# A change to a kernel

A Trainium2 kernel in raw Bass. Each change is traced through the code before it is run; then its result is given, and at the end why.

## The inputs

From the reference program:

~~~python
kernel_name = 'mk_sandwich_d2_jaxref_r4_2e6fb7'
~~~

The reference program's inputs, by name, type and shape:

~~~text
L0_attn_x: float32 [8, 1024, 256]
L0_attn_W_attn: float32 [256, 768]
L0_attn_b_attn: float32 [768]
L0_attn_W_proj: float32 [256, 256]
L0_attn_b_proj: float32 [256]
L0_ffn_w_router: float32 [256]
L0_ffn_W_qkv: float32 [768, 256]
L0_ffn_W_out: float32 [256, 256]
L0_ffn_g1: float32 [256]
L0_ffn_g2: float32 [256]
L0_ffn_W1: float32 [682, 256]
L0_ffn_W2: float32 [682, 256]
L0_ffn_W3: float32 [256, 682]
L1_attn_Wq: float32 [256, 256]
L1_attn_bq: float32 [256]
L1_attn_Wk: float32 [256, 256]
L1_attn_bk: float32 [256]
L1_attn_Wv: float32 [256, 256]
L1_attn_bv: float32 [256]
L1_attn_Wo: float32 [256, 256]
L1_attn_bo: float32 [256]
L1_attn_sample_idx: int32 [35]
L1_ffn_ln_gamma: float32 [256]
L1_ffn_ln_beta: float32 [256]
L1_ffn_fc1_q: int32 [256, 1024]
L1_ffn_fc1_scales: float32 [2, 1024]
L1_ffn_fc1_bias: float32 [1024]
L1_ffn_fc2_q: int32 [1024, 256]
L1_ffn_fc2_scales: float32 [8, 256]
L1_ffn_fc2_bias: float32 [256]
~~~

## The kernel

This version passes the check below. Parts that the changes do not touch are left out, as marked.

~~~python
import math
from contextlib import ExitStack
import numpy as np
import concourse.bass as bass
from concourse import mybir
F32 = mybir.dt.float32
BF16 = mybir.dt.bfloat16
I32 = mybir.dt.int32
U32 = mybir.dt.uint32
ALU = mybir.AluOpType
ACT = mybir.ActivationFunctionType
AX = mybir.AxisListType
P = 128
B, T, C = 8, 1024, 256
NT = T // P
KC = C // P
H = 16
D = C // H
HC = H // KC
BANK = 512
NHALF = T // BANK
# ... lines 22 to 27 left out
HU = H * S
MT = 5
MR = HU // MT
# ... lines 31 to 34 left out
NEG = -1e30
# ... lines 36 to 38 left out
class Memory:
# ... lines 40 to 48 left out
    def sb(self, name, shape, dt=F32):
        return self.stack.enter_context(self.nc.sbuf_tensor(name, shape, dt))
    def sem(self, name):
        s = self.stack.enter_context(self.nc.semaphore(name))
        self.sems.append(s)
        return s
# ... lines 55 to 61 left out
        self.nc.all_engine_barrier()
def spread(ap, axis, n):
    ap = ap.unsqueeze(axis)
    shape = list(ap.shape)
    shape[axis] = n
    return ap.to_broadcast(shape)
def over_partitions(row, n=P):
    return row.partition_broadcast(n)
def setup_attention(nc, io, w, ps, mem):
    with Memory(nc) as m:
        loaded = m.sem("loaded")
        x_loaded = m.sem("x_loaded")
        made = m.sem("made")
        zeroed = m.sem("zeroed")
        turned = m.sem("turned")
        cols = m.sem("cols")
        rows = m.sem("rows")
        wqkv_raw = mem["pt"][:, 0, :, :].rearrange("p h n -> p (h n)")[:, 0:KC * 3 * C]\
            .rearrange("p (k n) -> p k n", k=KC)
        brow = mem["yt"][0:1, 0, 0:2 * C]
        brot = mem["yt"][0:1, 1, 0:2 * C]
        ropec = m.sb("ropec", [P, H * D // 2])
        ropes = m.sb("ropes", [P, H * D // 2])
        one = m.sb("one", [1, 1])
        t0 = m.sb("t0", [P, H * D // 2])
# ... lines 87 to 90 left out
        iota_i = m.sb("iota_i", [P, T], I32)
# ... lines 92 to 101 left out
        with nc.Block() as block:
# ... lines 103 to 110 left out
            def _(g):
# ... lines 112 to 115 left out
                nc.gpsimd.iota(iota_i[:, :], pattern=[[1, T]], base=0, channel_multiplier=0)
                nc.gpsimd.iota(iota_c[:, :], pattern=[[P, NT]], base=0, channel_multiplier=1)
                g.wait_ge(made, 3)
                nc.gpsimd.affine_select(out=w["ident"][:, :], in_=w["ident"][:, :], compare_op=ALU.not_equal,
                                        fill=1.0, base=0, pattern=[[-1, P]], channel_multiplier=1)
                nc.gpsimd.affine_select(out=w["bdmask"][:, :, :], in_=w["bdmask"][:, :, :], compare_op=ALU.is_ge,
                                        fill=0.0, base=0, pattern=[[-D, HC], [0, S1]],
                                        channel_multiplier=1).then_inc(made, 1)
                g.wait_ge(made, 4)
                nc.gpsimd.affine_select(out=w["bdmask"][:, :, :], in_=w["bdmask"][:, :, :], compare_op=ALU.is_ge,
                                        fill=0.0, base=D - 1, pattern=[[D, HC], [0, S1]],
                                        channel_multiplier=-1).then_inc(made, 1)
                g.wait_ge(zeroed, 1)
                nc.gpsimd.affine_select(out=w["mask_qk"][:, :], in_=w["zeros16"][:, :], compare_op=ALU.is_ge,
                                        fill=NEG, base=0, pattern=[[-1, P]], channel_multiplier=1)
                nc.gpsimd.affine_select(out=w["mask_kq"][:, :], in_=w["zeros16"][:, :], compare_op=ALU.is_ge,
# ... lines 132 to 143 stand in the diff
                v.wait_ge(loaded, 16 * len(loads))
                for src, dst, n in [(wqkv_raw[:, k, :], w["wqkv"][:, k, :], P) for k in range(KC)] \
                        + [(brow[:, :], brot[:, :], 1)]:
                    for qk in range(2):
                        a = src[:, qk * C:(qk + 1) * C].rearrange("p (n two) -> p n two", two=2)
                        o = dst[:, qk * C:(qk + 1) * C].rearrange("p (n two) -> p n two", two=2)
                        for into, x, y, op in ((0, 0, 1, ALU.subtract), (1, 1, 0, ALU.add)):
                            nc.vector.tensor_tensor(t0[0:n, :], a[:, :, x], ropec[0:n, :], ALU.mult)
                            nc.vector.tensor_tensor(t1[0:n, :], a[:, :, y], ropes[0:n, :], ALU.mult)
                            nc.vector.drain()
                            nc.vector.tensor_tensor(o[:, :, into], t0[0:n, :], t1[0:n, :], op)
                            nc.vector.drain()
# ... lines 156 to 179 left out
def setup_rest_and_top_tokens(nc, io, w, ps):
    with Memory(nc) as m:
        loaded = m.sem("loaded2")
        q_loaded = m.sem("q_loaded")
        padded = m.sem("padded")
        flipped = m.sem("flipped")
        flipped_out = m.sem("flipped_out")
        unpacked = m.sem("unpacked")
        scaled = m.sem("scaled")
        sc_full = m.sem("sc_full")
        sc_ready = m.sem("sc_ready")
        sc_out = m.sem("sc_out")
        sc_in = m.sem("sc_in")
        idx_ready = m.sem("idx_ready")
        idx_out = m.sem("idx_out")
# ... lines 195 to 200 left out
        s8 = m.sb("s8", [B, T])
# ... lines 202 to 241 left out
        with nc.Block() as block:
# ... lines 243 to 267 left out
            def _(v):
# ... lines 269 to 274 left out
                for n in range(ROUNDS_C):
                    t8 = slice(8 * n, 8 * n + 8)
                    nc.vector.max(top[:, t8], s8[:, :])
                    nc.vector.drain()
                    nc.vector.max_index(idx[:, t8], top[:, t8], s8[:, :])
                    nc.vector.drain()
                    if n < ROUNDS_C - 1:
                        nc.vector.match_replace(s8[:, :], top[:, t8], s8[:, :], -3e38)
                        nc.vector.drain()
# ... lines 284 to 294 left out
                nc.vector.drain()
# ... lines 296 to 309 left out
            def _(a):
                a.wait_ge(padded, 1)
                for n, (_, dst, k, r) in enumerate(pieces):
                    a.wait_ge(flipped, n + 1)
                    nc.scalar.copy(dst, ps[0:k, n % 4, 0:r]).then_inc(flipped_out, 1)
        m.clear()
TABLES = {
# ... lines 317 to 319 left out
    "iota_row": ([P, T], F32), "iota_col": ([P, NT], F32),
# ... lines 321 to 340 left out
PARTS = 3
Q_PARTS = (0, 0, 0, 1, 1, 2)
K_PARTS = (0, 1, 2, 0, 1, 0)
ROWS = len(Q_PARTS) * D
ROWS_M = ROWS + PARTS
SET_CHUNK = SETS // KC
MU = [(hh, i, n, min(BANK, (i + 1) * P - n * BANK))
      for hh in range(HS) for i in range(NT) for n in range(NHALF) if (i + 1) * P > n * BANK]
# ... lines 349 to 352 left out
def steps_of_turn(tail, attention, head):
    if not attention:
        order = []
        if tail:
# ... lines 357 to 360 left out
            order += [(kind, j) for kind in ("a_norm", "x1_stat", "xn1", "score") for j in range(NT)] + [("store",)]
# ... lines 362 to 401 left out
            put(19 + t, *[("a_norm", j) for j in tiles[2 * t:2 * t + 2]])
# ... lines 403 to 415 left out
    for t in range(SETS * n_eu + 1):
        rest = beside.get(t, [])
# ... lines 418 to 428 left out
def layer_stats(nc, stats, mv, tile, j):
    nc.vector.bn_stats(stats[:, j, :], tile)
    nc.vector.drain()
# ... lines 432 to 436 left out
def rstd_and_shift(nc, moments, rstd, shift, w, tmp, ready, count):
# ... lines 438 to 440 left out
    nc.gpsimd.tensor_tensor(rstd, tmp, w["mhalf"][:, 0:NT], ALU.pow).then_inc(ready, 1)
    nc.gpsimd.wait_ge(ready, count + 3)
    return nc.gpsimd.tensor_tensor(shift, shift, rstd, ALU.mult)
def attention_loop(nc, io, w, ps):
    with Memory(nc) as m:
        mem = {
            "x": m.sb("x", [P, NT, C]),
            "hstats": m.sb("hstats", [P, NT, 6]), "hmv": m.sb("hmv", [P, NT, 2]),
            "hrstd": m.sb("hrstd", [P, NT]), "htmp": m.sb("htmp", [P, NT]), "hshift": m.sb("hshift", [P, NT]),
            "xnt": m.sb("xnt", [P, KC, T]),
            "qk": m.sb("qk", [P, 2, T]),
            "part": m.sb("part", [P, 2, PARTS, T], BF16),
            "sq": m.sb("sq", [P, H, T], BF16),
            "sk": m.sb("sk", [P, H, T], BF16),
# ... lines 455 to 459 left out
            "pt": m.sb("pt", [P, 3, HS, BANK]),
            "yt": m.sb("yt", [P, SETS, T]),
            "rs": m.sb("rs", [P, 2, H]),
            "att": m.sb("att", [P, NT, C]),
# ... lines 464 to 471 left out
        e = {n: m.sem("a_" + n) for n in names}
        e["bank_filled"] = [m.sem(f"a_bank_filled{n}") for n in range(len(RING))]
        e["bank_taken"] = [m.sem(f"a_bank_taken{n}") for n in range(len(RING))]
        e["parts_out"] = [m.sem(f"a_parts_out{n}") for n in range(2 * KC)]
        e["stack_in"] = [m.sem(f"a_stack_in{n}") for n in range(KC)]
        e["nm_in"] = [m.sem(f"a_nm_in{s}") for s in range(SETS + 1)]
# ... lines 478 to 480 left out
        attention_turn(nc, io, w, ps, mem, e, 0, tail=False, attention=True, head=True)
# ... lines 482 to 487 left out
        attention_turn(nc, io, w, ps, mem, e, B, tail=True, attention=False, head=False)
        m.clear()
def attention_turn(nc, io, w, ps, mem, e, b, tail, attention, head):
# ... lines 491 to 494 left out
    x, xnt, qk, part, sq, sk, val = (mem[n] for n in ("x", "xnt", "qk", "part", "sq", "sk", "val"))
    mx, nm, nmr, nmp, pt, yt = (mem[n] for n in ("mx", "nm", "nmr", "nmp", "pt", "yt"))
    att, ynt, xr, sc = (mem[n] for n in ("att", "ynt", "xr", "sc"))
    R = HS * NT
# ... lines 499 to 503 left out
    with nc.Block() as block:
# ... lines 505 to 549 left out
        def _(g):
            for step in order:
# ... lines 552 to 556 left out
                elif kind == "a_norm" and step[1] == 0:
                    g.wait_ge(e["a_stat"], 1)
                    rstd_and_shift(nc, mem["tmv"], mem["trstd"][:, :], mem["tshift"][:, :], w, mem["ttmp"][:, :],
                                   e["tail_step"], 0).then_inc(e["a_rstd"], 1)
                    g.wait_ge(e["xr_in"], 16)
                    for j in range(NT):
                        g.wait_ge(e["a_norm"], j + 1)
# ... lines 564 to 570 left out
        def _(v):
            for step in order:
# ... lines 573 to 575 left out
                if kind == "max":
                    s, n_unit = a
                    hh, i, half, n = MU[n_unit]
# ... lines 579 to 581 left out
                elif kind == "rows":
                    nc.vector.drain()
# ... lines 584 to 589 left out
                    nc.vector.drain()
                    nc.vector.tensor_copy(nmp[:, 0, :], nmr[:, :])
                    nc.vector.drain()
                    nc.vector.tensor_tensor(nmr[:, :], nmr[:, :], nmp[:, 0, :], ALU.subtract)
                    nc.vector.drain()
                    nc.vector.tensor_copy(nmp[:, 1, :], nmr[:, :])
                    nc.vector.drain()
                    nc.vector.tensor_tensor(nmp[:, 2, :], nmr[:, :], nmp[:, 1, :], ALU.subtract)\
                        .then_inc(e["nmp_ready"], 1)
                elif kind == "parts":
# ... lines 600 to 606 left out
                    nc.vector.drain()
                    nc.vector.tensor_tensor(qk[:, r, half], qk[:, r, half], part[:, r, 0, half], ALU.subtract)
                    nc.vector.drain()
                    nc.vector.tensor_copy(part[:, r, 1, half], qk[:, r, half])
                    nc.vector.drain()
# ... lines 612 to 620 left out
                elif kind == "t1":
# ... lines 622 to 625 left out
                    nc.vector.drain()
# ... lines 627 to 629 left out
                elif kind == "proj":
# ... lines 631 to 634 left out
                    nc.vector.drain()
# ... lines 636 to 644 left out
                elif kind == "score":
# ... lines 646 to 649 left out
                    if j == NT - 1:
                        nc.vector.drain()
                        nc.vector.tensor_copy(w["scores"][:, bass.ds(b - 1, 1), :], spread(sc[:, :], 1, 1))
        @block.tensor
        def _(pe):
            for step in order:
# ... lines 656 to 661 left out
                if kind == "max":
                    s, n_unit = a
                    hh, i, half, n = MU[n_unit]
# ... lines 665 to 765 left out
        def _(act):
            for step in order:
# ... lines 768 to 781 left out
                elif kind == "y_out":
# ... lines 783 to 787 left out
                    nc.scalar.copy(yt[:, s, half * BANK:(half + 1) * BANK], ps[:, 6, :]).then_inc(e["yt_ready"], 1)
# ... lines 789 to 793 left out
                elif kind == "a_norm":
                    j, = a
                    act.wait_ge(e["a_rstd"], 1)
                    nc.scalar.activation(att[:, j, :], att[:, j, :], ACT.Identity, scale=mem["trstd"][:, j:j + 1],
                                         bias=mem["tshift"][:, j:j + 1]).then_inc(e["a_norm"], 1)
# ... lines 799 to 841 left out
    order += [("pt", 1), ("put", 0), ("o",), ("put", 1), ("ot",), ("xs",)] + [("a_norm", j) for j in tiles]
# ... lines 843 to 847 left out
def mod_loop(nc, io, w, ps):
    with Memory(nc) as m:
        mem = {
            "xm": m.sb("xm", [P, NT, C]), "idxb": m.sb("idxb", [P, CAP]),
            "oh": m.sb("oh", [P, NT, CAP]),
            "xs": m.sb("xs", [P, C]), "hn": m.sb("hn", [P, C]), "hnt": m.sb("hnt", [P, KC, P]),
            "qt": m.sb("cqt", [P, KC, P]),
            "kbd": m.sb("kbd", [P, KC, HC, P]),
# ... lines 856 to 863 left out
            "oht": m.sb("oht", [CAP, T]),
            "stats": m.sb("cstats", [P, NT, 6]), "mv": m.sb("cmv", [P, NT, 2]),
            "vtmp": m.sb("cvtmp", [P, NT]), "rstd": m.sb("crstd", [P, NT]),
            "xnt": m.sb("cxnt", [P, KC, T]), "xst": m.sb("xst", [P, KC, S]), "ks": m.sb("ks", [P, KC, S1]),
# ... lines 868 to 874 left out
        e = {n: m.sem("c_" + n) for n in names}
        e["pair_filled"] = [m.sem(f"c_pair_filled{n}") for n in range(SLOTS)]
        e["pair_taken"] = [m.sem(f"c_pair_taken{n}") for n in range(SLOTS)]
        with nc.Block() as block:
            @block.sync
            def _(sp):
                sp.dma_start(mem["idxb"][:, :], over_partitions(io["top_tokens"][0, :])).then_inc(e["first_in"], 16)
# ... lines 882 to 885 left out
        mod_turn(nc, io, w, ps, mem, e, 0, pick=True, block_out=False, post=False, next_pick=True, next_post=False)
        m.clear()
        mod_turn(nc, io, w, ps, mem, e, 1, pick=True, block_out=True, post=False, next_pick=True, next_post=True)
# ... lines 889 to 894 left out
        mod_turn(nc, io, w, ps, mem, e, B, pick=False, block_out=True, post=True, next_pick=False, next_post=True)
# ... lines 896 to 899 left out
def mod_turn(nc, io, w, ps, mem, e, b, pick, block_out, post, next_pick, next_post):
# ... lines 901 to 904 left out
     delta, x, xn, idxc, oht, stats, mv, vtmp, rstd, xnt, xst, ks, ksbd, q, qtt, mm) = (mem[n] for n in """xm idxb oh xs
# ... lines 906 to 920 left out
    with nc.Block() as block:
        @block.sync
        def _(sp):
            if next_pick:
                until_filled(sp, "xs")
                sp.dma_start(idxb[:, :], over_partitions(io["top_tokens"][b + 1, :])).then_inc(e["next_in"], 16)
                sp.dma_start(xm[:, :, :], rows("xn1", b + 1)).then_inc(e["next_in"], 16)
            if post:
# ... lines 929 to 931 left out
                sp.dma_start(rows("xn2", b - 2), xn[:, :, :]).then_inc(e["xn2_stored"], 16)
                until_filled(sp, "xt", NHALF - 1)
                until_filled(sp, "xst")
            if next_post:
# ... lines 936 to 941 left out
                sp.dma_start(xn[:, :, :], rows("xn1", b - 1)).then_inc(e["next_in"], 16)
# ... lines 943 to 952 left out
        def _(g):
            for step in order:
# ... lines 955 to 971 left out
                elif kind == "a_norm" and a[0] == 0:
                    g.wait_ge(e["a_stat"], 1)
                    rstd_of(nc, mv[:, :, 1], rstd[:, :], w, NT, EPS_LN, e["pool_step"], vtmp[:, :], 1)\
                        .then_inc(e["a_rstd"], 1)
                elif kind == "x2_stat":
                    j, = a
                    g.wait_ge(e["a_norm"], j + 1)
# ... lines 979 to 985 left out
        def _(v):
            for step in order:
# ... lines 988 to 996 left out
                elif kind == "xs":
# ... lines 998 to 1001 left out
                    nc.vector.drain()
# ... lines 1003 to 1023 left out
                elif kind == "less":
                    nc.vector.drain()
# ... lines 1026 to 1038 left out
                elif kind == "xa":
# ... lines 1040 to 1042 left out
                    nc.vector.drain()
# ... lines 1044 to 1055 left out
                elif kind == "ff":
# ... lines 1057 to 1060 left out
                    nc.vector.drain()
# ... lines 1062 to 1066 left out
                elif kind == "put":
# ... lines 1068 to 1073 left out
                    nc.vector.drain()
                    for j in range(4 * n, 4 * n + 4):
                        nc.vector.bn_stats(stats[:, j, :], xn[:, j, :])
                    nc.vector.drain()
# ... lines 1078 to 1081 left out
                elif kind == "a_norm":
                    j, = a
                    v.wait_ge(e["a_rstd"], 1)
                    nc.vector.tensor_scalar(xn[:, j, :], xn[:, j, :], mv[:, j, 0:1], rstd[:, j:j + 1],
                                            ALU.subtract, ALU.mult).then_inc(e["a_norm"], 1)
# ... lines 1087 to 1092 left out
                elif kind == "xn2":
                    j, = a
                    v.wait_ge(e["x2_rstd"], 1)
                    nc.vector.tensor_scalar(xn[:, j, :], x[:, j, :], mv[:, j, 0:1], rstd[:, j:j + 1],
                                            ALU.subtract, ALU.mult).then_inc(e["xn2_ready"], 1)
# ... lines 1098 to 1101 left out
                elif kind == "ks":
# ... lines 1103 to 1107 left out
                    nc.vector.drain()
                    nc.vector.reduce_sum(ks[:, :, S:S1], ks[:, :, 0:S], AX.X)
                    nc.vector.drain()
                    nc.vector.tensor_scalar(ks[:, :, S:S1], ks[:, :, S:S1], 1.0 / S, None, ALU.mult)
                    nc.vector.drain()
# ... lines 1113 to 1121 left out
                elif kind == "ms":
# ... lines 1123 to 1126 left out
                    nc.vector.drain()
                    nc.vector.tensor_tensor(mm[:, j, :, :], mm[:, j, :, :], of_heads[:, :, :, S],
                                            ALU.subtract).then_inc(taken[slot], 1)
                elif kind == "measure":
                    nc.vector.drain()
# ... lines 1132 to 1134 left out
        def _(pe):
# ... lines 1136 to 1145 left out
            for step in order:
# ... lines 1147 to 1154 left out
                if kind == "xs":
                    for j in range(NT):
                        pe.wait_ge(e["oh_ready"], j + 1)
                        last = nc.tensor.matmul(one[:, 0:C], oh[:, j, :], xm[:, j, :],
# ... lines 1159 to 1182 left out
                elif kind == "pt":
# ... lines 1184 to 1187 left out
                elif kind == "o":
                    until_taken(pe, "pt", 0)
                    until_taken(pe, "pt", 1)
                    for h in range(H):
                        last = nc.tensor.matmul(one[:, h * D:(h + 1) * D], pt[:, h, :], val[:, h * D:(h + 1) * D],
# ... lines 1193 to 1217 left out
                elif kind == "put":
                    n, = a
                    pe.wait_ge(e["oht_ready"], 1)
                    for t in range(4):
                        j = 4 * n + t
                        last = nc.tensor.matmul(both[:, t // 2, t % 2 * C:(t % 2 + 1) * C],
                                                oht[:, j * P:(j + 1) * P], delta[:, :], start=True, stop=True)
                elif kind == "xt":
                    n, = a
                    pe.wait_ge(e["xn2_ready"], 4 * (n + 1))
                    last = turn_tiles(xn, n, both)
                elif kind == "xst":
                    for k in range(KC):
                        for j in range(NT):
                            last = nc.tensor.matmul(one[:, k * S:(k + 1) * S], xn[:, j, k * P:(k + 1) * P],
# ... lines 1233 to 1239 left out
                elif kind == "q":
                    n, = a
                    until_taken(pe, "xt", n)
                    for t in range(4):
                        j = 4 * n + t
                        for k in range(KC):
                            last = nc.tensor.matmul(both[:, t // 2, t % 2 * C:(t % 2 + 1) * C],
                                                    xnt[:, k, j * P:(j + 1) * P], w["ps_wq"][:, k, :],
# ... lines 1248 to 1261 left out
        def _(act):
            chunks = {"hnt": hnt, "q_t": qt, "ot": ot, "hnt2": hnt2}
            for step in order:
# ... lines 1265 to 1269 left out
                if kind in chunks:
                    act.wait_ge(filled[slot], uses + 1)
                    nc.scalar.copy(chunks[kind][:, :, :], one[:, 0:C].rearrange("p (k t) -> p k t", k=KC))\
                        .then_inc(taken[slot], 1)
                elif kind == "val":
# ... lines 1275 to 1277 left out
                    nc.scalar.copy(val[:, :], one[:, 0:C]).then_inc(taken[slot], 1)
# ... lines 1279 to 1284 left out
                elif kind == "pt" and a[0] == 0:
                    act.wait_ge(filled[slot], uses + 1)
                    nc.scalar.copy(pt[:, 0:HC, :], both.rearrange("p two (h k) -> p (two h) k", k=P))\
# ... lines 1288 to 1292 left out
                elif kind in ("xt", "qt"):
                    n, = a
                    act.wait_ge(filled[slot], uses + 1)
                    nc.scalar.copy((xnt if kind == "xt" else qtt)[:, :, n * BANK:(n + 1) * BANK], both)\
                        .then_inc(taken[slot], 1)
def top_queries(nc, io, w, ps):
    with Memory(nc) as m:
        full = m.sem("d_full")
        ready = m.sem("d_ready")
        stored = m.sem("d_stored")
        ms = m.sb("ms", [P, T])
# ... lines 1304 to 1306 left out
        with nc.Block() as block:
# ... lines 1308 to 1313 left out
            def _(v):
# ... lines 1315 to 1317 left out
                nc.vector.drain()
                for n in range(ROUNDS_E):
                    t8 = slice(8 * n, 8 * n + 8)
                    nc.vector.max(top[:, t8], ms[:, :])
                    nc.vector.drain()
                    nc.vector.max_index(idx[:, t8], top[:, t8], ms[:, :])
                    nc.vector.drain()
                    if n < ROUNDS_E - 1:
                        nc.vector.match_replace(ms[:, :], top[:, t8], ms[:, :], -3e38)
                        nc.vector.drain()
# ... lines 1328 to 1335 left out
def chunks_of(mt):
    return [k for k in range(KC) if mt * MR < (k + 1) * HALF and (mt + 1) * MR > k * HALF]
def prob_steps(attention, forward):
    tiles = range(NT)
    first = [("oh", j) for j in tiles] + [("xt", n, k) for n in range(NHALF) for k in range(KC)] \
        + [("qtop", k) for k in range(KC)] + [("kt", cc, n) for cc in range(KC) for n in range(NHALF)] \
        + [("v", j) for j in tiles]
    second = [("s", 0), ("s", 1), ("vm",)]
    for mt in range(MT):
        second += [("s", mt + 2)] if mt + 2 < MT else []
        second += [("pt", mt), ("oht", mt)]
    second += [("base",)] + [("ot", k) for k in range(KC)] + [("g", mt) for mt in range(MT)] \
        + [("ctx", j) for j in tiles]
    norms = [(kind, j) for kind in ("a_norm", "x3_stat", "hh", "hh_stat", "hn") for j in tiles]
    products = []
    for n in range(NHALF):
        products += [("ht", n, k) for k in range(KC)]
        products += [("f1", n, f) for f in range(F2T)] + [("f2", 4 * n + t) for t in range(4)]
    after = [("r_norm", j) for j in tiles]
# ... lines 1355 to 1365 left out
        return out
    early = len(second) - NT - MT
    return [("load_x",)] + mixed(first, norms) + mixed(second[:early], products) \
        + second[early:early + MT] + after + second[early + MT:]
def prob_loop(nc, io, w, ps):
    with Memory(nc) as m:
        oh = m.sb("eoh", [P, NT, HU])
        mem = {
            "xn": m.sb("exn", [P, NT, C]), "q": m.sb("eq", [P, NT, C]),
# ... lines 1375 to 1388 stand in the diff
            "ht": m.sb("eht", [P, KC, T]), "yb": m.sb("eyb", [P, F2T, BANK]),
# ... lines 1390 to 1396 stand in the diff
        with nc.Block() as block:
            @block.vector
            def _(v):
                nc.vector.memset(mem["qbd"][:, :, :], 0.0)
                nc.vector.memset(mem["obd"][:, :, :], 0.0)
                nc.vector.memset(mem["mean1"][:, :], 1.0 / T)
            @block.sync
            def _(sp):
                sp.dma_start(mem["idxb"][:, :], over_partitions(io["top_queries"][0, :])).then_inc(e["first_in"], 16)
                with nc.allow_non_contiguous_dma(reason="560 indices as columns"):
                    sp.dma_start(mem["idxc"][:, :], io["top_queries"][0, :].rearrange("(m r) -> r m", r=MR))\
                        .then_inc(e["first_in"], 16)
                for name, source in (("xn", "xn2"), ("q", "q")):
# ... lines 1410 to 1412 left out
        m.clear()
        prob_turn(nc, io, w, ps, mem, e, 0, attention=True, forward=False, following=True)
        m.clear()
        with nc.Fori(1, B - 1) as b:
            prob_turn(nc, io, w, ps, mem, e, b, attention=True, forward=True, following=True)
            m.clear()
        prob_turn(nc, io, w, ps, mem, e, B - 1, attention=True, forward=True, following=False)
        m.clear()
        prob_turn(nc, io, w, ps, mem, e, B, attention=False, forward=True, following=False)
# ... lines 1422 to 1430 stand in the diff
            def rows(name, n):
                return io[name][n].rearrange("(j p) c -> p j c", p=P)
            if forward:
                sp.dma_start(x[:, :, :], rows("x2", b - 1)).then_inc(e["x_in"], 16)
            if following:
                sp.wait_ge(e["oh_ready"], NT)
                sp.dma_start(idxb[:, :], over_partitions(io["top_queries"][b + 1, :])).then_inc(e["next_in"], 16)
                sp.wait_ge(e["xnt_ready"], NHALF * KC)
                sp.dma_start(xn[:, :, :], rows("xn2", b + 1)).then_inc(e["next_in"], 16)
                sp.wait_ge(e["qb_full"], KC)
                sp.dma_start(q[:, :, :], rows("q", b + 1)).then_inc(e["next_in"], 16)
                sp.wait_ge(e["oht_ready"], MT)
                with nc.allow_non_contiguous_dma(reason="560 indices as columns"):
                    sp.dma_start(idxc[:, :], io["top_queries"][b + 1, :].rearrange("(m r) -> r m", r=MR))\
# ... lines 1445 to 1454 left out
        def _(g):
            if not forward:
                return
            def rstd_step(var, n, done):
                rstd_of(nc, var, rstd[:, :], w, NT, EPS_LN, e["pool_step"], mem["vtmp"][:, :], n)\
                    .then_inc(e[done], 1)
            rstd_step(mv[:, :, 1], 1, "a_rstd")
            g.wait_ge(e["x_in"], 16)
            for j in range(NT):
                g.wait_ge(e["a_norm"], j + 1)
                nc.gpsimd.tensor_tensor(x[:, j, :], x[:, j, :], att[:, j, :], ALU.add).then_inc(e["x3_ready"], 1)
            g.wait_ge(e["x3_stat"], 1)
            rstd_step(fmv[:, :, 1], 2, "x3_rstd")
            g.wait_ge(e["hh_stat"], 1)
            rstd_step(fmv[:, :, 1], 3, "hh_rstd")
            for j in range(NT):
                g.wait_ge(e["hn_ready"], j + 1)
                nc.gpsimd.tensor_tensor(hh[:, j, :], hh[:, j, :], w["fc2_b"][:, :], ALU.add)\
                    .then_inc(e["hb_ready"], 1)
            g.wait_ge(e["r_stat"], 1)
            rstd_step(fmv[:, :, 1], 4, "r_rstd")
            for j in range(NT):
                g.wait_ge(e["r_norm"], j + 1)
                nc.gpsimd.tensor_tensor(x[:, j, :], x[:, j, :], hh[:, j, :], ALU.add).then_inc(e["out_ready"], 1)
        @block.vector
        def _(v):
            def normalise(dst, src, moments, j, ready):
                nc.vector.tensor_scalar(dst[:, j, :], src[:, j, :], moments[:, j, 0:1], rstd[:, j:j + 1],
                                        ALU.subtract, ALU.mult).then_inc(e[ready], 1)
            for step in order:
                kind, a = step[0], step[1:]
                if kind == "oh":
                    j, = a
                    nc.vector.tensor_scalar(oh[:, j, :], idxb[:, :], w["iota_col"][:, j:j + 1], None,
                                            ALU.is_equal).then_inc(e["oh_ready"], 1)
                elif kind == "oht":
                    mt, = a
                    nc.vector.tensor_scalar(oht[:, mt, :], w["iota_row"][0:MR, :], idxc[:, mt:mt + 1], None,
                                            ALU.is_equal).then_inc(e["oht_ready"], 1)
                elif kind == "qtop":
                    k, = a
                    v.wait_ge(e["qb_full"], k + 1)
                    nc.vector.tensor_tensor(qbd[:, k, k * HALF:(k + 1) * HALF].rearrange("p (h u) -> p h u", u=S),
                                            ps[:, 4 + k, 0:HALF].rearrange("p (h u) -> p h u", u=S),
                                            w["bdmask"][:, :, 0:S], ALU.mult).then_inc(e["qbd_ready"], 1)
                elif kind == "v":
                    j, = a
                    v.wait_ge(e["v_full"], j + 1)
                    nc.vector.tensor_tensor(vv[:, j, :], ps[:, 4 + j % 2, 0:C], w["ps_bv"][:, :],
                                            ALU.add).then_inc(e["v_ready"], 1)
                elif kind == "s":
# ... lines 1506 to 1508 left out
                    nc.vector.tensor_reduce(nmx[:, mt:mt + 1], ps[0:MR, b0:b0 + 2, :], AX.XY, ALU.max, negate=True)
                    nc.vector.drain()
                    nc.vector.tensor_scalar(nb[:, mt:mt + 1], nmx[:, mt:mt + 1], SCALE, None,
                                            ALU.mult).then_inc(e["nb_ready"], 1)
                elif kind == "vm":
                    v.wait_ge(e["vm_full"], 1)
                    nc.vector.tensor_copy(vm[:, :], ps[:, 4, 0:KC])
                    nc.vector.drain()
                    for k in range(KC):
                        last = nc.vector.tensor_copy(vmr[:, k, :], vm[:, k:k + 1].to_broadcast([P, P]))
                    last.then_inc(e["vmr_ready"], 1)
                elif kind == "pt":
                    mt, = a
                    v.wait_ge(e["exp_ready"], mt + 1)
                    nc.vector.reciprocal(sums[:, mt:mt + 1], sums[:, mt:mt + 1])
                    nc.vector.drain()
                    nc.vector.tensor_scalar(pr[:, mt % 3, :], pr[:, mt % 3, :], sums[:, mt:mt + 1], None,
                                            ALU.mult).then_inc(e["pn_ready"], 1)
                    v.wait_ge(e["pt_full"], 2 * mt + 2)
                    nc.vector.tensor_copy(pt[:, 4:8, mt * MR:(mt + 1) * MR],
                                          ps[:, 5, 0:4 * MR].rearrange("p (j r) -> p j r", r=MR))\
                        .then_inc(e["pt_ready_v"], 1)
                elif kind == "base":
                    v.wait_ge(e["base_full"], 1)
                    nc.vector.tensor_tensor(base[:, :], ps[:, 2, 0:C], w["ps_bo"][:, :], ALU.add)\
                        .then_inc(e["base_ready"], 1)
                elif kind == "ot":
                    k, = a
                    v.wait_ge(e["ot_full"], k + 1)
                    nc.vector.scalar_tensor_tensor(
# ... lines 1539 to 1544 stand in the diff
                    if forward:
                        v.wait_ge(e["r_ready"], NT)
                    nc.vector.tensor_tensor(att[:, j, :], ps[:, 2 + j % 2, 0:C], base[:, :],
                                            ALU.add).then_inc(e["ctx_ready"], 1)
                    nc.vector.drain()
                    layer_stats(nc, stats, mv, att[:, j, :], j)
                elif kind == "a_norm":
                    v.wait_ge(e["a_rstd"], 1)
                    normalise(att, att, mv, a[0], "a_norm")
                elif kind == "x3_stat":
                    j, = a
                    v.wait_ge(e["x3_ready"], j + 1)
                    last = layer_stats(nc, fstats, fmv, x[:, j, :], j)
                    if j == NT - 1:
                        last.then_inc(e["x3_stat"], 1)
                elif kind == "hh":
                    v.wait_ge(e["x3_rstd"], 1)
                    normalise(hh, x, fmv, a[0], "hh_ready")
                elif kind == "hh_stat":
                    j, = a
                    if j == 0:
                        nc.vector.drain()
                    last = layer_stats(nc, fstats, fmv, hh[:, j, :], j)
                    if j == NT - 1:
                        last.then_inc(e["hh_stat"], 1)
                elif kind == "hn":
                    v.wait_ge(e["hh_rstd"], 1)
                    normalise(att, hh, fmv, a[0], "hn_ready")
                elif kind == "f2":
# ... lines 1574 to 1576 left out
                    nc.vector.tensor_tensor(hh[:, j, :], ps[:, 6 + j % 2, 0:C], hh[:, j, :],
                                            ALU.add).then_inc(e["r_ready"], 1)
                    nc.vector.drain()
                    last = layer_stats(nc, fstats, fmv, hh[:, j, :], j)
                    if j == NT - 1:
                        last.then_inc(e["r_stat"], 1)
                elif kind == "r_norm":
                    v.wait_ge(e["r_rstd"], 1)
                    normalise(hh, hh, fmv, a[0], "r_norm")
        @block.tensor
        def _(pe):
# ... lines 1588 to 1592 left out
            for step in order:
                kind, a = step[0], step[1:]
                if kind == "xt":
                    n, k = a
                    turned(xn, 2 * n + k, n, k, "xnt_full")
                elif kind == "qtop":
                    k, = a
                    for j in range(NT):
                        if k == 0:
                            pe.wait_ge(e["oh_ready"], j + 1)
                        last = nc.tensor.matmul(ps[:, 4 + k, 0:HALF], q[:, j, k * P:(k + 1) * P],
                                                oh[:, j, k * HALF:(k + 1) * HALF], start=(j == 0), stop=(j == NT - 1))
                    last.then_inc(e["qb_full"], 1)
                elif kind == "kt":
# ... lines 1607 to 1611 left out
                    for k in range(KC):
                        last = nc.tensor.matmul(ps[:, u % 2, :], w["ps_wk"][:, k, cc * P:(cc + 1) * P],
                                                xnt[:, k, n * BANK:(n + 1) * BANK], start=(k == 0), stop=(k == KC - 1))
                    last.then_inc(e["kt_full"], 1)
                elif kind == "v":
# ... lines 1617 to 1621 left out
                    for k in range(KC):
                        last = nc.tensor.matmul(ps[:, 4 + j % 2, 0:C], xnt[:, k, j * P:(j + 1) * P],
                                                w["ps_wv"][:, k, :], start=(k == 0), stop=(k == KC - 1))
                    last.then_inc(e["v_full"], 1)
                elif kind == "s":
# ... lines 1627 to 1631 left out
                    for n in range(NHALF):
                        for k in cs:
                            last = nc.tensor.matmul(ps[0:MR, 2 * (mt % 2) + n, :], qbd[:, k, mt * MR:(mt + 1) * MR],
                                                    kt[:, k, n * BANK:(n + 1) * BANK],
                                                    start=(k == cs[0]), stop=(k == cs[-1]))
                    last.then_inc(e["s_full"], 1)
                elif kind == "vm":
                    pe.wait_ge(e["v_ready"], NT)
                    for k in range(KC):
                        for j in range(NT):
                            last = nc.tensor.matmul(ps[:, 4, k:k + 1], vv[:, j, k * P:(k + 1) * P], mean1[:, :],
                                                    start=(j == 0), stop=(j == NT - 1))
                    last.then_inc(e["vm_full"], 1)
                elif kind == "pt":
# ... lines 1646 to 1651 left out
                    for j in range(NT):
                        last = nc.tensor.transpose(ps[:, 4 + j // 4, (j % 4) * MR:(j % 4 + 1) * MR],
                                                   pr[:, mt % 3, j * P:(j + 1) * P], w["ident"][0:MR, 0:MR])
                        if j % 4 == 3:
                            last.then_inc(e["pt_full"], 1)
                elif kind == "base":
                    pe.wait_ge(e["exp_ready"], MT)
                    for k in range(KC):
                        last = nc.tensor.matmul(ps[:, 2, 0:C], vmr[:, k, :], w["ps_wo"][:, k, :],
                                                start=(k == 0), stop=(k == KC - 1))
                    last.then_inc(e["base_full"], 1)
                elif kind == "ot":
                    k, = a
                    pe.wait_ge(e["pt_ready_a"], MT)
                    pe.wait_ge(e["pt_ready_v"], MT)
                    for j in range(NT):
                        last = nc.tensor.matmul(ps[:, k, 0:HALF], vv[:, j, k * P:(k + 1) * P],
                                                pt[:, j, k * HALF:(k + 1) * HALF], start=(j == 0), stop=(j == NT - 1))
                    last.then_inc(e["ot_full"], 1)
                elif kind == "g":
                    mt, = a
# ... lines 1673 to 1679 stand in the diff
                    last.then_inc(e["g_full"], 1)
                elif kind == "ctx":
                    j, = a
                    if j == 0:
                        pe.wait_ge(e["g_ready"], MT)
                        pe.wait_ge(e["oht_ready"], MT)
                        pe.wait_ge(e["base_ready"], 1)
# ... lines 1687 to 1694 stand in the diff
                    if n:
                        pe.wait_ge(e["r_ready"], 4 * n - 1 + k)
                    pe.wait_ge(e["hn_ready"], 4 * (n + 1))
                    turned(att, 6 + k % 2, n, k, "ht_full")
                elif kind == "f1":
                    n, f = a
                    if f < 2:
                        pe.wait_ge(e["ht_ready"], KC * (n + 1))
                    else:
                        pe.wait_ge(e["y_ready"], n * F2T + f - 1)
                    for k in range(KC):
                        last = nc.tensor.matmul(ps[:, 6 + f % 2, :], w["fc1"][:, k, f * P:(f + 1) * P],
                                                ht[:, k, n * BANK:(n + 1) * BANK],
                                                start=(k == 0), stop=(k == KC - 1))
                    last.then_inc(e["f1_full"], 1)
                elif kind == "f2":
# ... lines 1711 to 1716 left out
                    for f in range(F2T):
                        last = nc.tensor.matmul(ps[:, 6 + j % 2, 0:C], yb[:, f, t * P:(t + 1) * P],
# ... lines 1719 to 1721 left out
        def _(act):
            for step in order:
                kind, a = step[0], step[1:]
                if kind == "xt":
                    n, k = a
                    act.wait_ge(e["xnt_full"], KC * n + k + 1)
                    nc.scalar.copy(xnt[:, k, n * BANK:(n + 1) * BANK], ps[:, 2 * n + k, :]).then_inc(e["xnt_ready"], 1)
                elif kind == "kt":
# ... lines 1730 to 1732 left out
                    nc.scalar.activation(kt[:, cc, n * BANK:(n + 1) * BANK], ps[:, u % 2, :], ACT.Identity,
                                         bias=w["ps_bk"][:, cc:cc + 1]).then_inc(e["kt_ready"], 1)
                elif kind == "s":
# ... lines 1736 to 1739 left out
                    b0 = 2 * (mt % 2)
                    nc.scalar.activation(pr[:, mt % 3, :].rearrange("p (n t) -> p n t", n=NHALF),
                                         ps[0:MR, b0:b0 + 2, :], ACT.Exp, bias=nb[:, mt:mt + 1], scale=SCALE,
                                         accum_out=sums[:, mt:mt + 1]).then_inc(e["exp_ready"], 1)
                elif kind == "pt":
                    mt, = a
                    act.wait_ge(e["pt_full"], 2 * mt + 1)
                    nc.scalar.copy(pt[:, 0:4, mt * MR:(mt + 1) * MR],
                                   ps[:, 4, 0:4 * MR].rearrange("p (j r) -> p j r", r=MR)).then_inc(e["pt_ready_a"], 1)
# ... lines 1749 to 1755 stand in the diff
                    nc.scalar.activation(ht[:, k, n * BANK:(n + 1) * BANK], ps[:, 6 + k % 2, :], ACT.Identity,
                                         scale=w["gamma"][:, k:k + 1],
                                         bias=w["beta"][:, k:k + 1]).then_inc(e["ht_ready"], 1)
                elif kind == "f1":
                    n, f = a
                    act.wait_ge(e["f1_full"], n * F2T + f + 1)
                    if n:
                        act.wait_ge(e["f2_full"], 4 * n)
                    nc.scalar.activation(yb[:, f, :], ps[:, 6 + f % 2, :], ACT.Silu,
# ... lines 1765 to 1767 left out
        ps = m.stack.enter_context(nc.psum_tensor("ps", [P, 8, BANK], F32))
# ... lines 1769 to 1784 left out
_SCRATCH = {"parts": ((2 * KC, PARTS, P, T), BF16), "nm_parts": ((PARTS, HS * NT, P), BF16),
            "x1": ((B, T, C), F32), "xn1": ((B, T, C), F32),
            "scores": ((B * NT, P), F32), "top_tokens": ((B, CAP), F32),
            "x2": ((B, T, C), F32), "xn2": ((B, T, C), F32), "q": ((B, T, C), F32), "top_queries": ((B, HU), F32)}
def kernel(**inputs):
# ... lines 1790 to 1802 left out
    io["out"] = nc.dram_tensor("out_0_dram", (B, T, C), F32, kind="ExternalOutput").ap()
# ... lines 1804 to 1806 left out
~~~

## The check

Each version is built for the chip and then run in the instruction-level simulator with its race detector on. The run must end, and the outputs must be finite and agree with the reference within bounds. A version can fail by a data race, a semaphore race, a deadlock, NaN or inf, wrong values, a read of memory that it has not written, or a refusal by the build. The simulator fills memory that was never written with NaN and refuses most reads of bytes that still belong to an earlier tile.

## Change 1, to the kernel above

~~~diff
--- before.py
+++ after.py
@@ -132,12 +132,12 @@
                                         fill=NEG, base=0, pattern=[[1, P]], channel_multiplier=-1)
                 nc.gpsimd.affine_select(out=w["mask_f32"][:, :], in_=w["zeros32"][:, :], compare_op=ALU.is_ge,
                                         fill=NEG, base=0, pattern=[[-1, P]], channel_multiplier=1)
+                nc.gpsimd.memset(mem["sk"][ROWS:P, :, :], 1.0)
             @block.vector
             def _(v):
                 nc.vector.memset(w["zeros32"][:, :], 0.0)
                 nc.vector.memset(w["zeros16"][:, :], 0.0).then_inc(zeroed, 1)
                 nc.vector.memset(mem["val"][:, :, :, D:32], 0.0)
-                nc.vector.memset(mem["sk"][ROWS:P, :, :], 1.0)
                 nc.vector.memset(mem["mx"][:, :, :, :], -3e38)
                 nc.vector.drain()
                 nc.vector.memset(mem["val"][:, :, :, D:D + 1], 1.0)
@@ -1375,14 +1375,15 @@
             "idxb": m.sb("eidxb", [P, HU]), "idxc": m.sb("eidxc", [MR, MT]),
             "oh": oh,
             "pt": oh,
-            "oht": m.sb("eoht", [MR, MT, T]),
+            "oht": m.sb("eoht", [MR, MT, T], BF16),
             "xnt": m.sb("exnt", [P, KC, T]), "kt": m.sb("ekt", [P, KC, T]), "vv": m.sb("evv", [P, NT, C]),
             "qbd": m.sb("qbd", [P, KC, HU]),
             "obd": m.sb("obd", [P, KC, HU]),
             "nmx": m.sb("nmx", [MR, MT]), "nb": m.sb("nb", [MR, MT]), "sums": m.sb("sums", [MR, MT]),
             "pr": m.sb("pr", [MR, 3, T]),
             "vm": m.sb("vm", [P, KC]), "vmr": m.sb("vmr", [P, KC, P]), "mean1": m.sb("mean1", [P, 1]),
-            "gg": m.sb("gg", [MR, MT, C]), "base": m.sb("base", [P, C]),
+            "gg": m.sb("gg", [MR, PARTS, MT, C], BF16),
+            "rest": m.sb("rest", [MR, 2, C]), "base": m.sb("base", [P, C]),
             "stats": m.sb("estats", [P, NT, 6]), "rstd": m.sb("erstd", [P, NT]), "vtmp": m.sb("evtmp", [P, NT]),
             "mv": m.sb("emv", [P, NT, 2]), "fmv": m.sb("efmv", [P, NT, 2]), "fstats": m.sb("efstats", [P, NT, 6]),
             "att": m.sb("eatt", [P, NT, C]), "x": m.sb("ex", [P, NT, C]), "hh": m.sb("ehh", [P, NT, C]),
@@ -1390,7 +1391,7 @@
         }
         names = """x_in next_in first_in oh_ready oht_ready xnt_full xnt_ready qb_full qbd_ready kt_full kt_ready
             v_full v_ready s_full nb_ready exp_ready pn_ready pt_full pt_ready_a pt_ready_v vm_full vmr_ready ot_full
-            obd_ready g_full g_ready base_full base_ready ctx_full ctx_ready a_rstd a_norm x3_ready x3_stat
+            obd_ready g_full g_first g_less g_ready base_full base_ready ctx_full ctx_ready a_rstd a_norm x3_ready x3_stat
             x3_rstd hh_ready hh_stat hh_rstd hn_ready hb_ready ht_full ht_ready f1_full y_ready f2_full r_ready r_stat
             r_rstd r_norm out_ready stored pool_step""".split()
         e = {n: m.sem("e_" + n) for n in names}
@@ -1422,9 +1423,9 @@
         m.clear()
 def prob_turn(nc, io, w, ps, mem, e, b, attention, forward, following):
     order = prob_steps(attention, forward)
-    (xn, q, idxb, idxc, oh, pt, oht, xnt, kt, vv, qbd, obd, nmx, nb, sums, pr, vm, vmr, mean1, gg, base, stats,
+    (xn, q, idxb, idxc, oh, pt, oht, xnt, kt, vv, qbd, obd, nmx, nb, sums, pr, vm, vmr, mean1, gg, rest, base, stats,
      rstd, mv, fmv, fstats, att, x, hh, ht, yb) = (mem[n] for n in """xn q idxb idxc oh pt oht xnt kt vv qbd obd nmx nb
-        sums pr vm vmr mean1 gg base stats rstd mv fmv fstats att x hh ht yb""".split())
+        sums pr vm vmr mean1 gg rest base stats rstd mv fmv fstats att x hh ht yb""".split())
     with nc.Block() as block:
         @block.sync
         def _(sp):
@@ -1539,6 +1540,16 @@
                         obd[:, k, k * HALF:(k + 1) * HALF].rearrange("p (h u) -> p h u", u=S),
                         ps[:, k, 0:HALF].rearrange("p (h u) -> p h u", u=S), vm[:, k:k + 1],
                         w["bdmask"][:, :, 0:S], ALU.subtract, ALU.mult).then_inc(e["obd_ready"], 1)
+                elif kind == "g":
+                    mt, = a
+                    v.wait_ge(e["g_first"], mt + 1)
+                    nc.vector.tensor_tensor(rest[:, mt % 2, :], ps[0:MR, 4 + mt % 2, 0:C], gg[:, 0, mt, :],
+                                            ALU.subtract).then_inc(e["g_less"], 1)
+                    nc.vector.drain()
+                    nc.vector.tensor_copy(gg[:, 1, mt, :], rest[:, mt % 2, :])
+                    nc.vector.drain()
+                    nc.vector.tensor_tensor(gg[:, 2, mt, :], rest[:, mt % 2, :], gg[:, 1, mt, :],
+                                            ALU.subtract).then_inc(e["g_ready"], 1)
                 elif kind == "ctx":
                     j, = a
                     v.wait_ge(e["ctx_full"], j + 1)
@@ -1673,7 +1684,7 @@
                     cs = chunks_of(mt)
                     pe.wait_ge(e["obd_ready"], cs[-1] + 1)
                     if mt >= 2:
-                        pe.wait_ge(e["g_ready"], mt - 1)
+                        pe.wait_ge(e["g_less"], mt - 1)
                     for k in cs:
                         last = nc.tensor.matmul(ps[0:MR, 4 + mt % 2, 0:C], obd[:, k, mt * MR:(mt + 1) * MR],
                                                 w["ps_wo"][:, k, :], start=(k == cs[0]), stop=(k == cs[-1]))
@@ -1687,8 +1698,10 @@
                     if j >= 2:
                         pe.wait_ge(e["ctx_ready"], j - 1)
                     for mt in range(MT):
-                        last = nc.tensor.matmul(ps[:, 2 + j % 2, 0:C], oht[:, mt, j * P:(j + 1) * P], gg[:, mt, :],
-                                                start=(mt == 0), stop=(mt == MT - 1))
+                        for p_ in range(PARTS):
+                            last = nc.tensor.matmul(ps[:, 2 + j % 2, 0:C], oht[:, mt, j * P:(j + 1) * P],
+                                                    gg[:, p_, mt, :], start=(mt == 0 and p_ == 0),
+                                                    stop=(mt == MT - 1 and p_ == PARTS - 1))
                     last.then_inc(e["ctx_full"], 1)
                 elif kind == "ht":
                     n, k = a
@@ -1749,7 +1762,7 @@
                 elif kind == "g":
                     mt, = a
                     act.wait_ge(e["g_full"], mt + 1)
-                    nc.scalar.copy(gg[:, mt, :], ps[0:MR, 4 + mt % 2, 0:C]).then_inc(e["g_ready"], 1)
+                    nc.scalar.copy(gg[:, 0, mt, :], ps[0:MR, 4 + mt % 2, 0:C]).then_inc(e["g_first"], 1)
                 elif kind == "ht":
                     n, k = a
                     act.wait_ge(e["ht_full"], KC * n + k + 1)
~~~

### Trace

1. The hunks in order.
- Hunk 1: the memset of `mem["sk"][ROWS:P, :, :]` to 1.0 moves from VectorE to the end of the GpSimd stream of `setup_attention`. `sk` is bf16, partitions 96 to 127 (ROWS = 6·16 = 96).
- Hunk 2: `oht` becomes BF16; `gg` becomes `[MR, PARTS, MT, C]` BF16; new fp32 `rest` `[MR, 2, C]`.
- Hunks 3 and 4: new semaphores `g_first` and `g_less`; the name `rest` is unpacked.
- Hunk 5: new VectorE step "g": reads banks 4/5 and `gg[:, 0]`, writes `rest`, `gg[:, 1]`, `gg[:, 2]`; increments `g_less` and `g_ready`.
- Hunk 6: TensorE "g" waits on `g_less` instead of `g_ready` before reusing bank `4 + mt % 2`.
- Hunk 7: TensorE "ctx" accumulates MT·PARTS = 15 bf16 matmuls into bank `2 + j % 2`.
- Hunk 8: ScalarE copies to `gg[:, 0, mt, :]` and increments `g_first`.

2. Constants. The DMA reason string says "560 indices", so HU = 560, S = 35 and MR = 112. HALF is defined in omitted lines; the views `(h u)` with u = S against `bdmask` with HC = 8 give 280. `chunks_of` gives [0], [0], [0,1], [1], [1] for mt = 0..4.

3. Is the moved memset legal and ordered? The operand is SBUF, starts at partition 96 and spans 32 partitions. The Trainium skill ("GPSIMD Engine Reference") lists `memset` among GpSimd's operations. The preceding GpSimd instructions write `mask_qk`, `mask_kq` and `mask_f32`, none of which is `sk`, so the cross-core ordering warning concerns no shared bytes. The memset carried no increment or wait before, so no count moves. The printed part of `setup_attention` touches `pt`, `yt`, `val` and `mx`, and `sk` nowhere else. Lines 103–115 and 156–179 are left out.

4. Does the memset finish before the attention turn uses those rows? ROWS_M = 99 suggests that rows 96–98 feed matmuls later. Those uses lie in `attention_turn`, in another `nc.Block()`, and `Memory` ends a method with `self.nc.all_engine_barrier()` (line 62). The printed `mask_f32` affine_select sat last on GpSimd with no increment, and its result is consumed after the same boundary. The memset now takes that place and depends on that barrier. The call site in `setup_attention` is among the omitted lines, so nothing printed shows a fault here.

5. Bank 4/5 handoff, trip by trip.
- mt = 0: TensorE waits `obd_ready` ≥ 1, writes bank 4, `g_full` = 1. ScalarE waits `g_full` ≥ 1, reads bank 4, `g_first` = 1. VectorE waits `g_first` ≥ 1, reads bank 4, `g_less` = 1.
- mt = 1: the same on bank 5, all counts reach 2.
- mt = 2: TensorE rewrites bank 4 after `g_less` ≥ 1. That increment sits on the VectorE read of bank 4, which itself followed `g_first` ≥ 1, so both readers are done.
- mt = 3: bank 5 after `g_less` ≥ 2.
- mt = 4: bank 4 after `g_less` ≥ 3, the read for mt = 2.
Can ScalarE and VectorE read one bank together? ScalarE's read for mt + 2 needs `g_full` ≥ mt + 3, which follows `g_less` ≥ mt + 1. ScalarE's read for mt + 1 is on the other bank. The Trainium skill ("PSUM — Partial Sum Buffer") forbids even read against read within a bank, and `v.wait_ge(e["g_first"], mt + 1)` keeps them apart.

6. VectorE's own chain. Within a trip, `rest` is written, drained, then read by the copy; `gg[:, 1]` is written, drained, then read by the last subtract. Is `rest` overwritten while still read? The last subtract of trip mt reads `rest[:, mt % 2]`, and the next instruction writes the other half. The same half is rewritten at mt + 2, with the two `nc.vector.drain()` calls of trip mt + 1 in between. Across turns, `m.clear()` separates trip 4 from trip 0. Every read of `rest`, `gg[:, 0]` and `gg[:, 1]` has a writer under that name in the same trip.

7. Neighbours on VectorE. Before "g" 0 comes "ot" 1, which reads bank 1 and writes `obd`, or, with `forward` true, "f2" 7 (on bank 7 and `hh`); no operand is shared. After "g" 4 come `r_norm` (on `hh`) or "ctx" 0 (on `att` and bank 2). The new instructions touch none of these.

8. Semaphore counts. Each of `g_first`, `g_less` and `g_ready` has one incrementing engine and reaches 5 per attention turn. `pe.wait_ge(e["g_ready"], MT)` at j = 0 is met only by the last subtract of mt = 4, and VectorE's queue is strict FIFO with drains behind the earlier trips. `gg[:, 0, mt]` is covered through `g_first`. The two new semaphores come from `m.sem`, which appends them to `self.sems`. The allocation grows by two; the total cannot be formed from the printed lines.

9. Deadlock? In `order` the tail is the five "g" steps, then `after`, then "ctx". VectorE "g" mt waits on ScalarE "g" mt, which waits on TensorE "g" mt, which waits on `obd_ready` (VectorE "ot", earlier in the order) and `g_less` of mt − 2 (earlier). `r_norm` waits `r_rstd` from GpSimd, fed by `r_stat` from "f2", which precedes "g". Each wait points backward in the order. With `attention` false the function returns early on omitted lines; the last turn's list is not altered by the diff.

10. Are banks 4/5 free of other users during the longer read window? After "g", TensorE runs "ctx" on banks 2/3 only, and only after `g_ready` ≥ 5. The forward products use banks 6/7. VectorE's new reads meet no writer.

11. The new "ctx" matmuls. The stationary operand is `oht[:, mt, j*P:(j+1)*P]`, [112, 128] bf16. The moving operand is `gg[:, p_, mt, :]`, [112, 256] bf16, contiguous. Dtypes match, the output is fp32 with 256 columns in one bank. `start` holds only at (0, 0) and `stop` only at (4, 2), so the group has one first matmul and 14 accumulations. Bank reuse still waits `ctx_ready` ≥ j − 1: j = 2 needs 1 and j = 7 needs 6.

12. Dtypes and values. `oht` is written by `is_equal` on fp32 `iota_row` against the fp32 pointer scalar `idxc`. The comparison is done in fp32 and only 0 or 1 is stored, both exact in bf16. The split is g0 = bf16(g), rest = g − g0 (exact in fp32), g1 = bf16(rest), g2 = bf16(rest − g1). Three parts carry about 24 bits, and products with 0 or 1 are exact and summed in fp32 PSUM. The first subtract has one PSUM tensor input, which is allowed. The last has two SBUF inputs, both starting at partition 0. All bf16 writes go to SBUF, so the narrow PSUM write rule does not arise. The Trainium skill ("VectorE: DVE Perf Modes") states fp32 internal compute with conversion of operands, which covers the mixed fp32/bf16 inputs. No bf16 accumulator is introduced.

13. Space per partition. `oht` goes from 20,480 to 10,240 bytes; `gg` from 5,120 to 7,680; `rest` adds 2,048. The net change is −5,632 bytes.

14. Weighing. No printed line yields a certain fault. The riskiest new access in the loop is VectorE's read of `ps[0:MR, 4 + mt % 2, 0:C]`, closed in front by `v.wait_ge(e["g_first"], mt + 1)` and behind by `pe.wait_ge(e["g_less"], mt - 1)`. The remaining doubt is the moved `sk` memset, which carries no increment and rests on the `all_engine_barrier()` after setup; an omitted access to `sk` inside setup would show as a data race. The version is expected to pass.

Verdict before the run: it passes the check (chance of passing: 82 in 100).

### Result

The version failed with a data race.

~~~text
RaceCondition: Serialization hazard (Pool instruction with Q7 core 6 writing SBUF partitions 96-111 then Pool instruction with Q7 core 0 writing SBUF partitions 96-111): the earlier instruction is Pool instruction #17 and engine Pool is only synchronized with Pool instructions through #13 when the current instruction issues; two Q7 cores both reading, or both writing, the same 16 SBUF partitions at the same time can corrupt data and hang the Pool engine (seen on trn2 hardware). Make the Pool engine wait for the earlier instruction's completion before it issues the current one.
Earlier instruction:
I-84 :  PL TensorScalarAffineSelect out=[dt.float32@w_mask_f32_set:[[128, 128], [1, 128]]] in=[R[Pool_val_-246811958_85], dt.float32@w_zeros32_set:[[128, 128], [1, 128]]] base=0 pattern=[[-1, 128]] channel_multiplier=1 compare_op=AluOpType.is_ge fill_value=nan 
Current instruction:
I-87 :  PL Memset out=[dt.bfloat16@sk_set+1572864:[[16384, 32], [1, 16384]]] mode=Const constant=16256 
~~~

## Trying a fix

The message names two Pool instructions. The earlier, #17, is the `mask_f32` affine_select: it starts at partition 0, so core 6 writes partitions 96-111. The current one is the moved memset of `mem["sk"][ROWS:P, :, :]`: it starts at partition 96, and cores are counted from the start partition, so core 0 writes partitions 96-111. The bytes differ, but the partitions are the same. The last wait that names a Pool increment is `g.wait_ge(made, 4)`, which fits "through #13"; the second `bdmask` select and the three mask selects follow it. Moving the memset line to GpSimd set this off. The repair has to make Pool wait for #17 to complete before the memset. A semaphore of its own keeps the counts of `made` intact, which left-out lines likely wait on.

~~~diff
--- before.py
+++ after.py
@@ -74,4 +74,5 @@
         made = m.sem("made")
         zeroed = m.sem("zeroed")
+        masks_done = m.sem("masks_done")
         turned = m.sem("turned")
         cols = m.sem("cols")
@@ -132,5 +133,7 @@
                                         fill=NEG, base=0, pattern=[[1, P]], channel_multiplier=-1)
                 nc.gpsimd.affine_select(out=w["mask_f32"][:, :], in_=w["zeros32"][:, :], compare_op=ALU.is_ge,
-                                        fill=NEG, base=0, pattern=[[-1, P]], channel_multiplier=1)
+                                        fill=NEG, base=0, pattern=[[-1, P]], channel_multiplier=1)\
+                    .then_inc(masks_done, 1)
+                g.wait_ge(masks_done, 1)
                 nc.gpsimd.memset(mem["sk"][ROWS:P, :, :], 1.0)
             @block.vector
~~~

The `mask_f32` select increments `masks_done` on completion and Pool waits for 1, so core 6 has finished partitions 96-111 before core 0 starts there. The wait needs only an earlier Pool instruction, so it cannot deadlock. One semaphore is added, registered through `m.sem`. The remaining risks are a Pool instruction after the memset, which relies on the closing barrier, and a fault in the `gg` split that the early stop hid; the handoffs traced there look sound. Chance of passing: 85 in 100.

The patched version passed the check.

The run confirms the order between the `mask_f32` select and the memset; on a chip the patched version was not run. The patch cures the fault and keeps both the memset on GpSimd and the `gg` split. It gives up the overlap of the select's tail with the memset. That left-out lines wait on `made` was a guess, marked as likely, and the run does not test it. No other printed place needs the same mending.

## Why change 1 failed

The deciding rule comes from the message: two Q7 cores must not both read, or both write, the same 16 partitions at once, even in different tensors. The Trainium skill ("GPSIMD Engine Reference") states that consecutive Pool instructions are no barrier between cores.

Before the change, the unwaited mask selects each covered partitions from 0, so each core kept its own partitions from one to the next, and the memset ran on VectorE. The message reports corruption and hangs seen on trn2.

The trace in hindsight. Step 3 visited the pair and closed it wrongly: "none of which is `sk`, so the cross-core ordering warning concerns no shared bytes." It assumed that disjoint tensors make unwaited Pool neighbours safe. The step itself noted that the operand "starts at partition 96", while the three selects just before it write `[:, :]` from partition 0. That change of start partition with no wait between was the printed sign.

Step 4 looked only downstream, and "The memset now takes that place" leaned on the passing code's arrangement. Step 14 then placed the doubt on the barrier and on omitted accesses to `sk`; the conflict lay with the printed predecessor, so its "No printed line yields a certain fault" was false.

The counts of steps 2, 5, 8, 11 and 13 recount correctly, and that code stands unchanged in the patched version, which passed the check. The trace named no second fault, and the run showed none.

To carry over. When an instruction is moved or added to the GpSimd stream, compare the start partition of each of its operands with those of the earlier Pool instructions that no wait or explicit drain on Pool has yet shown complete, and of those that follow it before a wait or an explicit drain covers it. Where the starts differ, the partition ranges overlap, and both operands are read or both are written, look for a completion wait between the two instructions, even if the tensors are different. A read of bytes that another core has just written needs such a wait too.
